# A change to a kernel

A Trainium2 kernel in raw Bass. Each change is traced through the code before it is run; then its result is given, and at the end why.

## The inputs

From the reference program:

~~~python
kernel_name = 'mk_xattn_ffn_d1_seqx_r4_7d5f06'
~~~

The reference program's inputs, by name, type and shape:

~~~text
x: float32 [32, 256, 256]
ctx_1024: float32 [32, 256, 256]
mask_BxS2_bf0: bool [32, 256]
L0_xattn_Wq: float32 [256, 1024]
L0_xattn_Wk: float32 [256, 1024]
L0_xattn_Wv: float32 [256, 1024]
L0_xattn_Wo: float32 [1024, 256]
L0_xattn_bo: float32 [256]
L0_ffn_router_w: float32 [32, 256]
L0_ffn_router_b: float32 [32]
L0_ffn_weights1: float32 [32, 256, 64]
L0_ffn_bias1: float32 [32, 64]
L0_ffn_weights2: float32 [32, 64, 256]
L0_ffn_bias2: float32 [32, 256]
~~~

## The kernel

This version passes the check below. Parts that the changes do not touch are left out, as marked.

~~~python
import numpy as np
import concourse.bass as bass
import concourse.mybir as mybir
F32 = mybir.dt.float32
F32R = mybir.dt.float32r
BF16 = mybir.dt.bfloat16
I32 = mybir.dt.int32
U32 = mybir.dt.uint32
U8 = mybir.dt.uint8
ALU = mybir.AluOpType
ACT = mybir.ActivationFunctionType
AX = mybir.AxisListType
B, N, D, H, DH = 32, 256, 256, 16, 64
INNER = H * DH
E, FH_ = 32, 64
PAIRS = H // 2
STEPS = B * PAIRS
TOK = B * N
PAGE = 128
PAGES = (TOK - (E - 1) + PAGE - 1) // PAGE + (E - 1)
ROW = 260
C_MEAN, C_RSTD, C_ID, C_EXP = 256, 257, 258, 259
GRP = 5
NRT, NFW, NFX, NFO = 24, 3, 4, 8
NFH = 3
NGRP = PAGES // GRP
ROUND = 1.5 * 2.0 ** 23 * PAGE
WARM = 15
PG = 15
FLT_MAX = float(np.finfo(np.float32).max)
EPS = 1e-5
ITEMS = [("v", 1, 0), ("xT", 0, 1), ("v", 2, 0), ("v", 3, 0), None, ("v", 0, 1), ("x2T", 0, -1), None]
AHEAD = 3
SPLIT_ROWS = B - 2
K_LG = 15
SLOTS = 4
NXR = 3
FIRST, LAST = -13, STEPS + 20
def later(b):
    return 5 if b < SPLIT_ROWS - 1 else 2 if b < SPLIT_ROWS else 0
def items_of(i):
    row, k = i // PAIRS, i % PAIRS
    out = []
    if 0 <= i + AHEAD < STEPS:
        out.append(("qk", (i + AHEAD) // PAIRS, (i + AHEAD) % PAIRS))
    if i == -1:
        out.append(("v", 0, 0))
    elif ITEMS[k] and i != -3:
        kind, idx, ahead = ITEMS[k]
        out.append((kind, row + ahead, idx))
    out += [("lg", b, 0) for b in range(B) if i == PAIRS * b + K_LG + later(b)]
    return [it for it in out if 0 <= it[1] < B]
def attention_ffn_kernel(nc, x, ctx, mask, wq, wk, wv, wo, bo, rwt, rb, w1, w2, b1, out):
    from contextlib import ExitStack
# ... lines 55 to 57 left out
    order = [it for i in range(FIRST, LAST) for it in items_of(i)]
    seq = {it: n for n, it in enumerate(order)}
    with ExitStack() as c:
        def sb(name, shape, dt=F32):
            return c.enter_context(nc.sbuf_tensor(name, shape, dt))
        def sem(name):
            return c.enter_context(nc.semaphore(name))
        pages = nc.dram_tensor("pages", [PAGES * PAGE, ROW], F32, kind="Internal").ap()
        pages_g = pages.rearrange("(g p) c -> p g c", p=128)
        with nc.sbuf_tensor("wqkv", [128, 6, 2, INNER], F32R) as WW:
            W = {n: [WW[:, 2 * k + part, :, :] for part in range(2)] for k, n in enumerate("qkv")}
        EW = sb("ew", [128, E, 2 * FH_ + D])
        WO = (sb("woh", [128, PAIRS, D], F32R), sb("wol", [128, PAIRS, D], F32R))
        RWT = sb("rwt", [128, 2, E])
        RB = sb("rb", [128, 2, E])
        BO = sb("bo", [128, 2, D])
# ... lines 74 to 81 left out
        X = sb("x", [128, 2, 2, D])
        CT = sb("ct", [128, 2, 2, N])
        XBO = sb("xbo", [128, 2, 2, D])
        XH = sb("xh", [128, 2, D])
        XT = (sb("xth", [128, 2, 2, N], F32R), sb("xtl", [128, 2, 2, N], F32R))
        CTT = (sb("ctth", [128, 2, 2, N], F32R), sb("cttl", [128, 2, 2, N], F32R))
        QK = sb("qk", [128, SLOTS, 4, N], F32R)
        QK2 = sb("qk2", [128, SLOTS, 2, 2, N], F32R)
        KD = sb("kd", [128, SLOTS, 2, N], F32R)
        V = sb("v", [128, 2, 2, INNER])
        PBT = sb("pbt", [128, 2, 2, 2, 386])
        PB, PT = PBT[:, 0, :, :, :], PBT[:, 1, :, :, :]
        OT = (sb("oth", [128, 2, N], F32R), sb("otl", [128, 2, N], F32R))
        MK = sb("mk", [128, 2, N], U8)
        MF = sb("mf", [128, N])
        MN = sb("mn", [128, N])
        M = sb("m", [128, 2, 384])
        DG = sb("dg", [128, 2, 128])
# ... lines 100 to 105 left out
        XR = sb("xr", [128, NXR, 2, ROW])
        XX = sb("xx", [128, 2, 2, D])
        XH2, X2T = XX[:, 0, :, :], XX[:, 1, :, :]
        LG = sb("lg", [128, 2, E])
        LS = sb("ls", [128, 2, E])
        X2P = sb("x2p", [128, 3, 2, N], BF16)
        RWP = sb("rwp", [128, 2, 3, E], BF16)
        rw_rest = sb("rwrest", [128, 2, E])
        mx8 = sb("mx8", [128, 2, 8])
        ix8 = sb("ix8", [128, 2, 8], U32)
        ixf = sb("ixf", [128, 2])
        OH = sb("oh", [128, 2, E], BF16)
        RK = sb("rk", [128, 2, E])
        cnt = sb("cnt", [128, 2, E])
        lim, off = sb("lim", [128, E]), sb("off", [128, E])
        incl = sb("incl", [128, 2, E])
        pg_d, need_t, lo, pg_nl, pg_D, pg_nD = (sb(n, [128, E]) for n in ("pgd", "need", "lo", "pgnl", "pgD", "pgnD"))
        pg_g, pg_gd, pg_a0, pg_a, pg_s = (sb(n, [128, 2, E]) for n in ("pgg", "pggd", "pga0", "pga", "pgs"))
        adr = sb("adr", [128, 2])
        adri = sb("adri", [128, 2, 2], I32)
        v_flat = V[:, :, :, :].rearrange("p a t n -> p (a t n)")
        pbt_flat = PBT[:, :, :, :, :].rearrange("p k a h n -> p (k a h n)")
        ct_flat = CT[:, :, :, :].rearrange("p a c n -> p (a c n)")
        x_flat = X[:, :, :, :].rearrange("p a t d -> p (a t d)")
        xbo_flat = XBO[:, :, :, :].rearrange("p a t d -> p (a t d)")
        xr_flat = XR[:, :, :, :].rearrange("p a t c -> p (a t c)")
        xx_flat = XX[:, :, :, :].rearrange("p a t d -> p (a t d)")
        def parts(a, n, count, at=0):
            return [a[:, at + j * n:at + (j + 1) * n] for j in range(count)]
        RT = parts(v_flat, ROW, 15) + parts(pbt_flat, ROW, NRT - 15)
        FX = parts(xx_flat, D, 4)
        FXT, FHT = parts(x_flat, D, 2), parts(x_flat, 128, NFH, 2 * D)
        FW = parts(xr_flat, 2 * FH_, NFW)
        B1 = xbo_flat[:, 0:E]
        FO = [MF[:, :], MN[:, :], DG[:, :, :].rearrange("p j n -> p (j n)")] + parts(M[:, :, :].rearrange("p j n -> p (j n)"), D, 3) + parts(XH[:, :, :].rearrange("p t d -> p (t d)"), D, 2)
        PIECES = [("q", 0, 128), ("k", 0, 128), ("q", 128, 512), ("k", 128, 512), ("v", 0, 512), ("q", 512, 1024), ("k", 512, 1024),
                  ("v", 512, 1024), ("o", 0, 4), ("o", 4, 8)]
        STG = [v_flat[:, 0:256], v_flat[:, 256:512], v_flat[:, 512:1280], v_flat[:, 1280:2048], pbt_flat[:, 0:1024], xr_flat[:, 0:1024],
               xx_flat[:, :], pbt_flat[:, 1544:2568], v_flat[:, 2048:3072], v_flat[:, 3072:4096]]
        def piece(k, part):
            n, c0, c1 = PIECES[k]
            if n == "o":
                return STG[k].rearrange("p (c n) -> p c n", n=D), WO[part][:, c0:c1, :]
            return STG[k].rearrange("p (c n) -> p c n", c=2), W[n][part][:, :, c0:c1]
        PS = c.enter_context(nc.psum_tensor("ps", [128, 8, 512], F32))
        B_S, B_PT, B_O, B_WO, B_IT = 0, 2, 4, 5, 6
        B_H, B_Y = 2, 4
        SCORES = ((B_S + 1, 0, 1, 1), (B_S, 0, 0, 0), (B_S, 128, 1, 0), (B_S, N, 0, 1))
        RKP = PS[:, B_O, 320:320 + 3 * E]
        l_w = [sem(f"l_w{k}") for k in range(len(PIECES))]
        l_qk = [sem(f"l_qk{j}") for j in range(SLOTS)]
        l_c = [sem(f"l_c{j}") for j in range(5)]
        l_x, l_ct, l_mk = ([sem(f"{n}{j}") for j in range(2)] for n in ("l_x", "l_ct", "l_mk"))
        l_pre = sem("l_pre")
        w_lo = [sem(f"w_lo{k}") for k in range(len(PIECES))]
        p_s, p_it, p_pt, p_pv, p_wo, p_rk = (sem(n) for n in ("p_s", "p_it", "p_pt", "p_pv", "p_wo", "p_rk"))
        a_w, a_ex, a_pt, a_oh, a_xt, a_ct, a_qk, a_v, a_x2t = (
            sem(n) for n in ("a_w", "a_ex", "a_pt", "a_oh", "a_xt", "a_ct", "a_qk", "a_v", "a_x2t"))
        (v_c, v_mx, v_rc, v_pn, v_ol, v_xt, v_st, v_xh, v_dg, v_x2, v_s2, v_xh2, v_lg, v_oh, v_cn, v_pg, v_ad, v_t, v_ql, v_fx, v_m8, v_mi, v_ex, v_ls) = (
            sem(n) for n in ("v_c", "v_mx", "v_rc", "v_pn", "v_ol", "v_xt", "v_st", "v_xh", "v_dg", "v_x2", "v_s2", "v_xh2",
                             "v_lg", "v_oh", "v_cn", "v_pg", "v_ad", "v_t", "v_ql", "v_fx", "v_m8", "v_mi", "v_ex", "v_ls"))
        g_c, g_rs, g_xb, g_m, g_r2, g_id, g_t, g_kd, g_ct, g_rw, g_p = (
            sem(n) for n in ("g_c", "g_rs", "g_xb", "g_m", "g_r2", "g_id", "g_t", "g_kd", "g_ct", "g_rw", "g_p"))
        g_sc = [[sem(f"g_sc{j}{t}") for t in range(2)] for j in range(NXR)]
        f_rt = [sem(f"f_rt{j}") for j in range(NRT)]
        f_w = [sem(f"f_w{j}") for j in range(3)]
        f_o = [sem(f"f_o{j}") for j in range(NFO)]
        fv_x, fp_t, fa_t, fa_w, fp_h, fa_h, fp_y, fv_o, fv_1 = (
            sem(n) for n in ("fv_x", "fp_t", "fa_t", "fa_w", "fp_h", "fa_h", "fp_y", "fv_o", "fv_1"))
        def waiter(eng):
            seen = {}
            def need(s, n):
                if n > seen.get(s.name, 0):
                    seen[s.name] = n
                    eng.wait_ge(s, n)
            return need
        def evacuated(n):
            if n < 0:
                return []
            kind, b, idx = order[n]
            return {"xT": [(a_xt, b + 1), (v_xt, b + 1)], "qk": [(a_qk, PAIRS * b + idx + 1), (v_ql, PAIRS * b + idx + 1)], "v": [(a_v, 4 * b + idx + 1)],
                    "x2T": [(a_x2t, b + 1)], "lg": [(v_lg, b + 1)]}[kind]
        def flat(a):
            return a.rearrange("p c n -> p (c n)")
        def bank_of(it):
            return B_IT + seq[it] % 2
        def step_of(b, k):
            return PAIRS * b + k + (later(b) if k >= K_LG else 0)
        def jobs(i, k):
            for b in range(B):
                if step_of(b, k) == i:
                    return b
        SPLITS = {-8: (0, 1), -7: (2,), -6: (3,), -2: (4,), -1: (5, 6), 0: (7,), 2: (8,), 4: (9,)}
        DVE_SPLITS = 5
        K_ST1, K_RS1, K_XH = -11, -9, -8
        K_LOAD, K_CT, K_M, K_DG, K_XB = -16, -8, -6, -1, -3
        K_X2, K_RS2, K_XH2, K_RK, K_PG, K_ADDR = 11, 11, 13, 18, 19, 22
        K_SPLIT = 16
        def split_low(eng, need, k):
            need(a_w, k + 1)
            src, hi = piece(k, 0)
            eng.tensor_tensor(piece(k, 1)[1], src, hi.bitcast(F32), ALU.subtract).then_inc(w_lo[k], 1)
        def expert_of(eng, need, j):
            need(f_rt[j % NRT], 16 * (j // NRT + 1))
            return eng.value_load(RT[j % NRT][0:1, C_EXP:C_EXP + 1].bitcast(I32), min_val=0, max_val=E - 1)
        block = c.enter_context(nc.Block())
        @block.sync
        def _(sp):
            need = waiter(sp)
            def load_x(b):
                if b >= 2:
                    need(v_xh, 2 * (b - 1))
                    need(g_xb, b - 1)
                sp.dma_start(X[:, b % 2, :, :], x_v[b]).then_inc(l_x[b % 2], 16)
            def load_context(b):
                if b >= 2:
                    need(g_ct, b - 1)
                sp.dma_start(CT[:, b % 2, :, :], c_v[b]).then_inc(l_ct[b % 2], 16)
            def load_mask(b):
                if b >= 2:
                    need(g_m, 4 * (b - 1))
                sp.dma_start(MK[:, b % 2, :], mask[b].partition_broadcast(128)).then_inc(l_mk[b % 2], 16)
            def load(b):
                load_x(b)
                load_context(b)
                if b >= 2:
                    load_mask(b)
            def spread(i):
                j = i % SLOTS
                need(g_kd, 1)
                need(v_ql, i + 1)
                need(p_s, 2 * (i - SLOTS + 1))
                for h in range(2):
                    own, other = slice(64 * h, 64 * h + 64), slice(64 - 64 * h, 128 - 64 * h)
                    sp.dma_start(QK2[own, j, h, :, :].bitcast(F32), QK[own, j, 0:2, :].bitcast(F32)).then_inc(l_qk[j], 16)
                    sp.dma_start(QK2[other, j, h, :, :].bitcast(F32), QK[own, j, 0:4:3, :].bitcast(F32)).then_inc(l_qk[j], 16)
                    sp.dma_start(KD[own, j, :, 128 * h:128 * h + 128].bitcast(F32), QK[own, j, 1:4:2, 0:128].bitcast(F32)).then_inc(l_qk[j], 16)
            def weights(k):
                n, c0, c1 = PIECES[k]
                src = {"q": wq, "k": wk, "v": wv, "o": wo}[n].rearrange("(c p) n -> p c n", p=128)
                sp.dma_start(piece(k, 0)[0], src[:, c0:c1, :] if n == "o" else src[:, :, c0:c1]).then_inc(l_w[k], 16)
            def constants():
                sp.dma_start(RWT[:, :, :], rwt.rearrange("(c p) e -> p c e", p=128)).then_inc(l_c[2], 16)
                sp.dma_start(RB[:, 0, :], rb.partition_broadcast(128)).then_inc(l_c[3], 16)
                sp.dma_start(RB[:, 1, :], rb.partition_broadcast(128)).then_inc(l_c[4], 16)
            load(0)
            for k in range(2):
                weights(k)
            load_mask(0)
            for k in range(2, 5):
                weights(k)
            load_x(1)
            sp.dma_start(BO[:, 0, :], bo.partition_broadcast(128)).then_inc(l_c[0], 16)
            sp.dma_start(BO[:, 1, :], bo.partition_broadcast(128)).then_inc(l_c[1], 16)
            weights(5)
            weights(6)
            load_context(1)
            weights(7)
            between = {0: (lambda: load_mask(1),), 1: (lambda: weights(8),), 2: (constants,), 3: (lambda: weights(9),)}
            need(g_c, 2)
            for i in range(FIRST, LAST):
                if 0 <= i + AHEAD < STEPS:
                    spread(i + AHEAD)
                    for load_next in between.get(i + AHEAD, ()):
                        load_next()
                b = jobs(i, K_LOAD)
                if b is not None and b >= 2:
                    load(b)
                g = i - 2
                if 0 <= g < NGRP:
                    sp.dma_start(pages_g[:, GRP * g:GRP * g + GRP, :],
                                 pre[:, :].unsqueeze(1).to_broadcast([128, GRP, ROW])).then_inc(l_pre, 16)
            need(p_it, max(seq[("qk", B - 1, PAIRS - 1)], seq[("v", B - 1, 3)]) + 1)
            sp.dma_start(EW[:, :, 0:2 * FH_], w1).then_inc(f_w[0], 16)
            sp.dma_start(EW[0:FH_ + 1, :, 2 * FH_:], w2).then_inc(f_w[1], 16)
            need(v_x2, B)
            sp.dma_start(B1[0:FH_, :], b1).then_inc(f_w[2], 16)
            for j in range(NXR):
                for t in range(2):
                    need(g_sc[j][t], 16 * len(range(j, B, NXR)))
            need(p_pv, STEPS)
            for j in range(PAGES):
                if j >= NRT:
                    need(fv_o, j - NRT + 1)
                    need(f_o[(j - NRT) % NFO], 16 * ((j - NRT) // NFO + 1))
                sp.dma_start(RT[j % NRT], pages[j * PAGE:j * PAGE + PAGE, :]).then_inc(f_rt[j % NRT], 16)
            for j in range(NFO):
                need(f_o[j], 16 * len(range(j, PAGES, NFO)))
        @block.tensor
        def _(pe):
# ... lines 296 to 300 left out
            def product(dst, stat, mov, first, last):
                (sh, sl), (mh, ml) = stat, mov
                pe.matmul(dst, sh, mh, start=first, stop=False)
                pe.matmul(dst, sh, ml, start=False, stop=False)
                return pe.matmul(dst, sl, mh, start=False, stop=last)
            def item(it):
                kind, b, idx = it
                n = seq[it]
                j = b % 2
                bank = PS[:, bank_of(it), :]
# ... lines 311 to 318 left out
                elif kind == "qk":
                    for k in (0, 1) if idx == 0 else (2, 3) if idx < 4 else (5, 6):
                        need(w_lo[k], 1)
                    need(g_ct, b + 1)
                    cols = slice(idx * 128, idx * 128 + 128)
                    for half, w, a in ((1, "k", CTT), (0, "q", XT)):
                        if w == "q":
                            need(a_xt, b + 1)
                        for n, (part, lo) in enumerate(((0, 0), (1, 0), (0, 1))):
                            if w == "q" and lo:
                                need(v_xt, b + 1)
                            for ch in range(2):
                                ins = pe.matmul(bank[:, half * N:half * N + N], W[w][part][:, ch, cols], a[lo][:, j, ch, :],
                                                start=n == 0 and ch == 0, stop=n == 2 and ch == 1)
                elif kind == "v":
                    t, half = idx % 2, idx // 2
                    need(w_lo[4 if half == 0 else 7], 1)
                    need(g_ct, b + 1)
                    for ch in range(2):
                        ins = product(bank, [a[:, j, ch, t * 128:t * 128 + 128] for a in CTT],
                                      [w[:, ch, half * 512:half * 512 + 512] for w in W["v"]], ch == 0, ch == 1)
                elif kind == "x2T":
                    need(v_xh2, 2 * (b + 1))
                    for ch in range(2):
                        for t in range(2):
                            ins = pe.transpose(bank[:, ch * 256 + t * 128:ch * 256 + t * 128 + 128],
                                               XH2[:, t, ch * 128:ch * 128 + 128], ident[:, :])
                elif kind == "lg" and b < SPLIT_ROWS:
                    need(g_rw, 5)
                    need(g_p, 5 * (b + 1))
                    for t in range(2):
                        for ch in range(2):
                            for part in range(3):
                                n = E * (3 - part)
                                ins = pe.matmul(bank[:, t * 3 * E:t * 3 * E + n], X2P[:, part, ch, t * 128:t * 128 + 128],
                                                RWP[:, ch, 0:3 - part, :].rearrange("p c e -> p (c e)"),
                                                start=ch == 0 and part == 0, stop=ch == 1 and part == 2, skip_group_check=True)
                elif kind == "lg":
                    need(l_c[2], 16)
                    need(a_x2t, b + 1)
                    for t in range(2):
                        for ch in range(2):
                            ins = pe.matmul(bank[:, t * E:t * E + E], X2T[:, ch, t * 128:t * 128 + 128], RWT[:, ch, :],
                                            start=ch == 0, stop=ch == 1)
                ins.then_inc(p_it, 1)
            def scores(i):
                j = i % SLOTS
                need(l_qk[j], 96 * (i // SLOTS + 1))
                need(v_mx, 4 * i)
                def second(h, dst):
                    r = slice(64 * h, 64 * h + 64)
                    pe.matmul(dst, QK2[:, j, h, 0, 128:N], QK2[:, j, h, 1, :], start=True, stop=False)
                    return pe.matmul(dst, QK[r, j, 2, 128:N], QK[r, j, 1, :], start=False, stop=True)
                second(1, PS[:, B_S + 1, 0:N]).then_inc(p_s, 1)
                for n, (q, k) in enumerate(((0, 0), (0, 1), (2, 0))):
                    pe.matmul(PS[:, B_S, 0:N], QK[:, j, q, 0:128], KD[:, j, k, :], start=n == 0, stop=n == 2)
                second(0, PS[:, B_S, N:2 * N]).then_inc(p_s, 1)
            def transposes(i):
                for h in range(2):
                    need(v_pn, 4 * i + 3 + h)
                    need(a_pt, 2 * (i - 1) + h + 1)
                    for k in range(3):
                        ins = pe.transpose(PS[:, B_PT + h, k * 128 + k // 2:k * 128 + k // 2 + 128],
                                           PB[:, i % 2, h, k * 128:k * 128 + 128], ident[:, :])
                    ins.then_inc(p_pt, 1)
            def ranks_of(b):
                i = min(step_of(b, K_RK) - 2, STEPS)
                need(v_oh, 2 * (b + 1))
                need(a_oh, i)
                need(v_ol, i)
                pe.matmul(RKP[:, 0:E], tri[:, :], OH[:, 0, :], start=True, stop=True)
                pe.matmul(RKP[:, E:2 * E], tri[:, :], OH[:, 1, :], start=True, stop=False)
                pe.matmul(RKP[:, E:2 * E], ones[:, :], OH[:, 0, :], start=False, stop=True)
                pe.matmul(RKP[:, 2 * E:3 * E], ones[:, :], OH[:, 0, :], start=True, stop=False)
                pe.matmul(RKP[:, 2 * E:3 * E], ones[:, :], OH[:, 1, :], start=False, stop=True).then_inc(p_rk, 1)
            def values(i):
                b, p = divmod(i, PAIRS)
                j = b % 2
                need(a_oh, i)
# ... lines 398 to 400 left out
                need(v_c, 5)
                need(a_v, 4 * b + (2 if p < 4 else 4))
                for k in range(2):
                    for h in range(2):
# ... lines 405 to 408 left out
            def project(i):
                b, p = divmod(i, PAIRS)
                need(w_lo[8 + p // 4], 1)
                need(a_oh, i + 1)
# ... lines 413 to 415 left out
                for t in range(2):
                    (oh, ol), (wh, wl) = [a[:, i % 2, t * 128:t * 128 + 128] for a in OT], [w[:, p, :] for w in WO]
                    dst = PS[:, B_WO, t * D:t * D + D]
                    pe.matmul(dst, oh, wh, start=p == 0 and t == 0, stop=False, skip_group_check=True)
                    pe.matmul(dst, oh, wl, start=False, stop=False, skip_group_check=True)
                    ins = pe.matmul(dst, ol, wh, start=False, stop=p == PAIRS - 1, skip_group_check=True)
                ins.then_inc(p_wo, 1)
            def keep_warm(n):
                need(v_mx, 4 * STEPS)
                for _ in range(n):
                    pe.matmul(PS[:, B_S, :], XT[0][:, 0, 0, 0:128], XT[0][:, 0, :, :], start=True, stop=True)
            for i in range(FIRST, LAST):
# ... lines 428 to 440 left out
                for it in its[-1:]:
                    item(it)
                b = jobs(i, K_RK)
                if b is not None:
                    ranks_of(b)
                if 0 <= i - 2 < STEPS:
# ... lines 447 to 449 left out
            def f_transposes(j):
                need(fv_x, j + 1)
                if j < 2:
                    need(v_mx, 4 * STEPS)
                need(fa_t, j - 1)
                for ch in range(2):
                    ins = pe.transpose(PS[:, j % 2, ch * 128:ch * 128 + 128], FX[j % NFX][:, ch * 128:ch * 128 + 128], ident[:, :])
                ins.then_inc(fp_t, 1)
            experts = {}
            def f_hidden(j):
                need(fa_t, j + 1)
                need(fa_w, j + 1)
                need(fa_h, j - 1)
                for ch in range(2):
                    ins = pe.matmul(PS[0:FH_, B_H + j % 2, 0:128], FW[j % NFW][:, ch * FH_:ch * FH_ + FH_],
                                    FXT[j % 2][:, ch * 128:ch * 128 + 128], start=ch == 0, stop=ch == 1)
                ins.then_inc(fp_h, 1)
            def f_out(j):
                need(f_w[1], 16)
                need(fa_h, j + 1)
                need(fv_o, j - 1)
                pe.matmul(PS[:, B_Y + j % 2, 0:D], FHT[j % NFH][0:FH_ + 1, :],
                          EW[0:FH_ + 1, bass.ds(experts[j], 1), 2 * FH_:].rearrange("p e n -> p (e n)"), start=True, stop=True).then_inc(fp_y, 1)
# ... lines 473 to 478 left out
            for j in range(PAGES + 2):
                if j < PAGES:
                    experts[j] = expert_of(pe, need, j)
                for k, job in enumerate((f_transposes, f_hidden, f_out)):
                    if 0 <= j - k < PAGES:
                        job(j - k)
        @block.scalar
        def _(act):
            need = waiter(act)
            def split(k):
                need(l_w[k], 16)
                src, hi = piece(k, 0)
                act.copy(hi, src).then_inc(a_w, 1)
            def evacuate(it):
                kind, b, idx = it
                if kind == "lg":
                    return
                j = b % 2
                bank = PS[:, bank_of(it), :]
                need(p_it, seq[it] + 1)
                if kind == "xT":
                    act.copy(XT[0][:, j, :, :].rearrange("p c n -> p (c n)"), bank).then_inc(a_xt, 1)
                elif kind == "qk":
                    i = PAIRS * b + idx
                    need(p_s, 2 * (i - SLOTS + 1))
                    act.copy(QK[:, i % SLOTS, 0:2, :].rearrange("p s n -> p (s n)"), bank).then_inc(a_qk, 1)
                elif kind == "v":
                    for k in range(4) if b == 0 else (8, 9):
                        need(w_lo[k], 1)
                    t, half = idx % 2, idx // 2
                    act.copy(V[:, j, t, half * 512:half * 512 + 512], bank).then_inc(a_v, 1)
                else:
                    need(g_p, 5 * min(b, SPLIT_ROWS))
                    act.copy(X2T[:, :, :].rearrange("p c n -> p (c n)"), bank).then_inc(a_x2t, 1)
            def context_high(b):
                need(l_ct[b % 2], 16 * (b // 2 + 1))
                if b >= 2:
                    need(p_it, max(seq[("qk", b - 2, PAIRS - 1)], seq[("v", b - 2, 3)]) + 1)
                act.copy(flat(CTT[0][:, b % 2, :, :]), flat(CT[:, b % 2, :, :])).then_inc(a_ct, 1)
            for i in range(FIRST, LAST):
                its = items_of(i)
                for k in SPLITS.get(i, ()):
                    split(k)
                if i == 0:
                    for it in its:
                        evacuate(it)
                    its = []
                b = jobs(i, K_CT)
                if b is not None:
                    context_high(b)
                if 0 <= i - 3 < STEPS:
# ... lines 530 to 533 left out
                if 0 <= i < STEPS:
                    for n, (_bank, _at, h, qb) in enumerate(SCORES):
                        q = 2 * h + qb
                        need(v_mx, 4 * i + n + 1)
# ... lines 538 to 550 left out
            def f_w1(j):
                need(f_w[0], 16)
                need(fp_h, j - NFW + 1)
                act.copy(FW[j % NFW], EW[:, bass.ds(experts[j], 1), 0:2 * FH_].rearrange("p e n -> p (e n)")).then_inc(fa_w, 1)
            def f_relu(j):
                need(f_w[2], 16)
                need(fp_h, j + 1)
                need(fp_y, j - NFH + 1)
                act.activation(FHT[j % NFH][0:FH_, :], PS[0:FH_, B_H + j % 2, 0:128], ACT.Relu, scale=1.0,
                               bias=B1[0:FH_, bass.ds(experts[j], 1)]).then_inc(fa_h, 1)
            def f_xt(j):
                need(fp_t, j + 1)
                need(fp_h, j - 1)
                act.copy(FXT[j % 2], PS[:, j % 2, 0:D]).then_inc(fa_t, 1)
            need(p_it, len(order))
            need(fv_1, NFH)
            for j in range(NXR):
# ... lines 568 to 578 left out
        def _(dve):
            need = waiter(dve)
            at = [0]
            def chain(ins):
                at[0] += 1
                ins.then_inc(v_t, 1)
                need(v_t, at[0])
# ... lines 586 to 589 left out
            def qk_low(it):
                i = PAIRS * it[1] + it[2]
                need(a_qk, i + 1)
                dve.tensor_tensor(QK[:, i % SLOTS, 2:4, :].rearrange("p s n -> p (s n)"), PS[:, bank_of(it), :],
                                  QK[:, i % SLOTS, 0:2, :].rearrange("p s n -> p (s n)").bitcast(F32), ALU.subtract).then_inc(v_ql, 1)
            def x_low(it):
                b = it[1]
                hi, lo = [flat(t[:, b % 2, :, :]) for t in XT]
                need(a_xt, b + 1)
                dve.tensor_tensor(lo, PS[:, bank_of(it), :], hi.bitcast(F32), ALU.subtract).then_inc(v_xt, 1)
            def stats1(b, t):
                need(l_x[b % 2], 16 * (b // 2 + 1))
                need(g_rs, 2 * b)
                need(v_st, 4 * b)
                need(v_xh, 2 * b)
                dve.bn_stats(st1[:, t, :], X[:, b % 2, t, :]).then_inc(v_st, 1)
            def moments1(b):
                for t in range(2):
                    need(v_st, 4 * b + t + 1)
                    dve.bn_aggr(mv1[:, t, :], st1[:, t, :]).then_inc(v_st, 1)
            def norm1(b):
                need(g_rs, 2 * (b + 1))
                need(v_st, 4 * (b + 1))
                if b >= 1:
                    need(p_it, seq[("xT", b - 1, 0)] + 1)
                for t in range(2):
                    dve.tensor_scalar(XH[:, t, :], X[:, b % 2, t, :], mv1[:, t, 0:1], rs1[:, t:t + 1],
                                      ALU.subtract, ALU.mult).then_inc(v_xh, 1)
            def degenerate(b):
                j = b % 2
                need(g_m, 4 * (b + 1))
                need(v_dg, 3 * b)
                need(v_fx, PAIRS * (b - 1))
                need(v_rc, 3 * PAIRS * (b - 1))
                dve.tensor_tensor_scan(DG[:, j, :], MF[:, 0:128], MF[:, 0:128], 1.0, ALU.mult, ALU.min).then_inc(v_dg, 1)
                dve.tensor_reduce(dgr[:, :], M[:, j, 0:128], AX.X, ALU.max).then_inc(v_dg, 1)
                need(v_dg, 3 * b + 2)
                dve.tensor_scalar(dg4[:, j, :], dgr[:, 0:1].to_broadcast([128, 2]),
                                  -FLT_MAX, float(N - 128), ALU.is_equal, ALU.mult).then_inc(v_dg, 1)
            def masked(i):
                b = i // PAIRS
                need(g_m, 4 * (b + 1))
                need(w_lo[4], 1)
                need(p_pt, 2 * (i - 1))
                need(a_ex, 4 * (i - 1))
                for n, (bank, at, h, qb) in enumerate(SCORES):
                    need(p_s, 2 * i + (n > 0) + 1)
                    q, s, width = 2 * h + qb, slice(qb * 128, 128 + 256 * qb), 128 + 128 * qb
                    dve.tensor_tensor_reduce(out=PB[:, i % 2, h, s], in0=PS[:, bank, at:at + width], in1=M[:, b % 2, s], scale=-0.125,
                                             scalar=FLT_MAX, op0=ALU.add, op1=ALU.min, accum_out=nm[:, i % 2, q:q + 1]).then_inc(v_mx, 1)
            def normalise(i):
                b, j = i // PAIRS, i % 2
                need(a_ex, 4 * i + 4)
                need(v_dg, 3 * (b + 1))
# ... lines 644 to 648 left out
                dve.reciprocal(recs[:, :, 0], sd[:, j, :]).then_inc(v_rc, 1)
                for n, q in enumerate((1, 3, 0, 2)):
                    need(v_rc, 3 * i + (2 if n < 2 else 3))
                    h, qb = q // 2, q % 2
                    buf = PB[:, j, h, qb * 128:128 + 256 * qb]
                    dve.tensor_scalar(buf, buf, rc[:, j, q:q + 1], None, ALU.mult).then_inc(v_pn, 1)
            def mean_rows(k):
                need(p_pv, k + 1)
                need(v_dg, 3 * (k // PAIRS + 1))
                dve.scalar_tensor_tensor(PS[:, B_O, 0:128], DG[:, k // PAIRS % 2, :], PS[:, B_O, N:N + 1], PS[:, B_O, 0:128],
                                         ALU.mult, ALU.add).then_inc(v_fx, 1)
            def o_low(k):
                need(a_oh, k + 1)
                dve.tensor_tensor(OT[1][:, k % 2, :], PS[:, B_O, 0:N], OT[0][:, k % 2, :].bitcast(F32), ALU.subtract).then_inc(v_ol, 1)
            def residual(b):
                j = b % NXR
                need(p_wo, PAIRS * (b + 1))
                need(g_xb, b + 1)
                for t in range(2):
                    need(g_sc[j][t], 16 * (b // NXR))
                need(w_lo[5], 1)
                dve.tensor_tensor(XR[:, j, :, 0:D], PS[:, B_WO, :].rearrange("p (t d) -> p t d", t=2), XBO[:, b % 2, :, :],
                                  ALU.add).then_inc(v_x2, 1)
            def stats2(b):
                need(v_x2, b + 1)
                need(v_s2, 4 * b)
                for t in range(2):
                    dve.bn_stats(st2[:, t, :], XR[:, b % NXR, t, 0:D]).then_inc(v_s2, 1)
            def moments2(b):
                for t in range(2):
                    need(v_s2, 4 * b + t + 1)
                    dve.bn_aggr(XR[:, b % NXR, t, C_MEAN:C_RSTD + 1], st2[:, t, :]).then_inc(v_s2, 1)
            def norm2(b):
                j = b % NXR
                need(g_r2, 2 * (b + 1))
                need(v_s2, 4 * (b + 1))
                if b >= 1:
                    need(p_it, seq[("x2T", b - 1, 0)] + 1)
                need(w_lo[6], 1)
                for t in range(2):
                    dve.tensor_scalar(XH2[:, t, :], XR[:, j, t, 0:D], XR[:, j, t, C_MEAN:C_MEAN + 1], XR[:, j, t, C_RSTD:C_RSTD + 1],
                                      ALU.subtract, ALU.mult).then_inc(v_xh2, 1)
            def logits(b):
                it = ("lg", b, 0)
                need(p_it, seq[it] + 1)
                need(l_c[3], 16)
                need(l_c[4], 16)
                need(v_mi, 2 * b)
                if b < SPLIT_ROWS:
                    need(v_lg, b)
                    dve.tensor_reduce(LS[:, :, :], PS[:, bank_of(it), 0:6 * E].rearrange("p (t c e) -> p t e c", t=2, c=3), AX.X,
                                      ALU.add).then_inc(v_ls, 1)
                    need(v_ls, b + 1)
                    sums = LS[:, :, :]
                else:
                    sums = PS[:, bank_of(it), 0:2 * E].rearrange("p (t e) -> p t e", t=2)
                dve.tensor_tensor(LG[:, :, :], sums, RB[:, :, :], ALU.add).then_inc(v_lg, 1)
            def greatest(b):
                need(v_lg, b + 1)
                for t in range(2):
                    dve.max(mx8[:, t, :], LG[:, t, :]).then_inc(v_m8, 1)
            def expert(b):
                need(v_m8, 2 * (b + 1))
                need(v_ex, 2 * b)
                for t in range(2):
                    dve.max_index(ix8[:, t, :], mx8[:, t, :], LG[:, t, :]).then_inc(v_mi, 1)
            def expert_out(b):
                need(v_mi, 2 * (b + 1))
                need(v_oh, 2 * b)
                dve.tensor_copy(ixf[:, :], ix8[:, :, 0]).then_inc(v_ex, 1)
                dve.tensor_copy(XR[:, b % NXR, :, C_EXP].bitcast(I32), ix8[:, :, 0]).then_inc(v_ex, 1)
            def one_hot(b):
                need(v_ex, 2 * (b + 1))
                need(v_ad, b)
                need(p_rk, b)
                for t in range(2):
                    dve.tensor_scalar(OH[:, t, :], iota[:, :], ixf[:, t:t + 1], None, ALU.is_equal).then_inc(v_oh, 1)
            def ranks(b):
                need(p_rk, b + 1)
                need(p_pv, min(step_of(b, K_RK) - 1, STEPS))
                need(v_cn, 2 * b)
                need(v_pg, PG * b)
                old, new = cnt[:, b % 2, :], cnt[:, (b + 1) % 2, :]
                dve.tensor_tensor(RK[:, :, :], RKP[:, 0:2 * E].rearrange("p (t e) -> p t e", t=2),
                                  old.unsqueeze(1).to_broadcast([128, 2, E]), ALU.add).then_inc(v_cn, 1)
                dve.tensor_tensor(new, RKP[:, 2 * E:3 * E], old, ALU.add).then_inc(v_cn, 1)
            def paged(b, k):
                need(v_pg, PG * b + k)
            def two(a):
                return a[:, :].unsqueeze(1).to_broadcast([128, 2, E])
            def new_rows(b):
                need(v_cn, 2 * b + 2)
                paged(b, 0)
                dve.scalar_tensor_tensor(pg_d[:, :], cnt[:, (b + 1) % 2, :], (PAGE - 1) / 2, lim[:, :], ALU.add, ALU.subtract).then_inc(v_pg, 1)
                dve.tensor_tensor(pg_g[:, :, :], RK[:, :, :], two(lim), ALU.is_ge).then_inc(v_pg, 1)
                dve.tensor_tensor(pg_a0[:, :, :], RK[:, :, :], two(off), ALU.add).then_inc(v_pg, 1)
            def new_pages(b):
                paged(b, 1)
                dve.tensor_scalar(need_t[:, :], pg_d[:, :], ROUND, ROUND, ALU.add, ALU.subtract).then_inc(v_pg, 1)
            def hand_out(b):
                paged(b, 4)
                dve.tensor_tensor_scan(incl[:, b % 2, :], onesf[:, :], need_t[:, :], incl[:, (b + 1) % 2, E - 1:E], ALU.mult, ALU.add).then_inc(v_pg, 1)
                dve.tensor_tensor(pg_nl[:, :], need_t[:, :], lo[:, :], ALU.add).then_inc(v_pg, 1)
            def shift(b):
                paged(b, 6)
                dve.tensor_tensor(pg_D[:, :], incl[:, b % 2, :], pg_nl[:, :], ALU.subtract).then_inc(v_pg, 1)
            def moved(b):
                paged(b, 7)
                dve.tensor_tensor(pg_gd[:, :, :], pg_g[:, :, :], two(pg_D), ALU.mult).then_inc(v_pg, 1)
            def place(b):
                paged(b, 8)
                dve.tensor_tensor(pg_a[:, :, :], pg_a0[:, :, :], pg_gd[:, :, :], ALU.add).then_inc(v_pg, 1)
            def select(b):
                paged(b, 9)
                for t in range(2):
                    dve.tensor_tensor_reduce(out=pg_s[:, t, :], in0=OH[:, t, :], in1=pg_a[:, t, :], scale=1.0, scalar=0.0,
                                             op0=ALU.mult, op1=ALU.add, accum_out=adr[:, t:t + 1]).then_inc(v_pg, 1)
            def addresses(b):
                paged(b, 11)
                if b >= 2:
                    for t in range(2):
                        need(g_sc[(b - 2) % NXR][t], 16 * ((b - 2) // NXR + 1))
                dve.tensor_copy(adri[:, b % 2, :], adr[:, :]).then_inc(v_ad, 1)
                dve.scalar_tensor_tensor(pg_nD[:, :], need_t[:, :], 0.0, pg_D[:, :], ALU.is_gt, ALU.mult).then_inc(v_pg, 1)
                dve.tensor_tensor(lim[:, :], lim[:, :], need_t[:, :], ALU.add).then_inc(v_pg, 1)
            def update(b):
                paged(b, 12)
                dve.tensor_tensor(off[:, :], off[:, :], pg_nD[:, :], ALU.add).then_inc(v_pg, 1)
                dve.tensor_tensor(lo[:, :], pg_nl[:, :], pg_nD[:, :], ALU.add).then_inc(v_pg, 1)
            need(g_c, 13)
            need(v_c, 4)
            FIRSTLY = ((K_PG, ranks),)
            EARLY = ((K_ST1 + 2, moments1), (K_XH, norm1), (K_DG, degenerate),
                     (K_X2, residual), (K_X2, stats2), (K_X2, moments2), (K_XH2, norm2), (K_LG + 1, greatest), (K_LG + 2, expert_out),
                     (K_PG, new_rows), (K_PG + 1, hand_out), (K_PG + 2, moved), (K_PG + 3, select), (K_PG + 4, update))
            LATE = ((K_ST1, lambda b: stats1(b, 0)), (K_ST1 + 1, lambda b: stats1(b, 1)),
                    (K_PG, new_pages), (K_PG + 1, shift), (K_PG + 2, place), (K_PG + 3, addresses),
                    (K_LG, logits), (K_LG + 1, expert), (K_LG + 2, one_hot))
            def run_jobs(i, todo):
                for k, job in todo:
                    b = jobs(i, k)
                    if b is not None:
                        job(b)
            for i in range(FIRST, LAST):
                its = items_of(i)
                for k in SPLITS.get(i, ()):
                    if k < DVE_SPLITS:
                        split_low(dve, need, k)
                if i == 0:
                    qk_low(its[0])
                    its = []
                if i == 1:
                    need(w_lo[7], 1)
                    dve.memset(PT[:, :, :, 385:386], 1.0 / N).then_inc(v_c, 1)
                run_jobs(i, FIRSTLY)
                if 0 <= i - 3 < STEPS:
                    mean_rows(i - 3)
                if 0 <= i < STEPS:
                    masked(i)
                if 0 <= i - 3 < STEPS:
                    o_low(i - 3)
                run_jobs(i, EARLY)
                if 0 <= i < STEPS:
                    normalise(i)
                for it in its:
                    if it[0] == "qk":
                        qk_low(it)
                    elif it[0] == "xT":
                        x_low(it)
                run_jobs(i, LATE)
            def f_norm(j):
                need(f_rt[j % NRT], 16 * (j // NRT + 1))
                need(fp_t, j - NFX + 1)
                r = RT[j % NRT]
                dve.tensor_scalar(FX[j % NFX], r[:, 0:D], r[:, C_MEAN:C_MEAN + 1], r[:, C_RSTD:C_RSTD + 1],
                                  ALU.subtract, ALU.mult).then_inc(fv_x, 1)
            def f_final(j):
                need(fp_y, j + 1)
                need(f_o[j % NFO], 16 * (j // NFO))
                dve.scalar_tensor_tensor(FO[j % NFO], PS[:, B_Y + j % 2, 0:D], 0.0, RT[j % NRT][:, 0:D],
                                         ALU.max, ALU.add).then_inc(fv_o, 1)
            need(p_pv, STEPS)
            for k in range(NFH):
                dve.memset(FHT[k][FH_:FH_ + 1, :], 1.0).then_inc(fv_1, 1)
            for j in range(-NFX + 1, PAGES + 2):
                if 0 <= j + NFX - 1 < PAGES:
                    f_norm(j + NFX - 1)
                if 0 <= j - 2 < PAGES:
                    f_final(j - 2)
        @block.gpsimd
        def _(gp):
            need = waiter(gp)
            at = [0]
            def chain(ins):
                at[0] += 1
                ins.then_inc(g_t, 1)
                need(g_t, at[0])
            done = [0]
            def const(ins):
                done[0] += 1
                ins.then_inc(g_c, 1)
                need(g_c, done[0])
            const(gp.memset(pre[:, :], 0.0))
            const(gp.memset(pre[:, C_ID:C_ID + 1].bitcast(I32), TOK))
            const(gp.memset(ident[:, :], 1.0))
            const(gp.affine_select(ident[:, :], ident[:, :], [[-1, 128]], ALU.is_equal, 0.0, base=0, channel_multiplier=1))
            const(gp.memset(tri[:, :], 1.0))
            const(gp.affine_select(tri[:, :], tri[:, :], [[1, 128]], ALU.is_gt, 0.0, base=0, channel_multiplier=-1))
            const(gp.iota(iota_i[:, :], [[1, E]], base=0, channel_multiplier=0))
            const(gp.tensor_copy(iota[:, :], iota_i[:, :]))
            const(gp.memset(mhalf[:, :], -0.5))
            const(gp.memset(lim[:, :], 0.0))
            const(gp.memset(off[:, :], 0.0))
            const(gp.memset(lo[:, :], 0.0))
            const(gp.memset(onesf[:, :], 1.0))
            def rstd1(b):
                need(v_st, 4 * (b + 1))
                need(v_xh, 2 * b)
                chain(gp.tensor_scalar(ve1[:, :], mv1[:, :, 1], EPS, None, ALU.add))
                gp.tensor_tensor(rs1[:, :], ve1[:, :], mhalf[:, :], ALU.pow).then_inc(g_rs, 2)
                need(g_rs, 2 * (b + 1))
            def context_low(b):
                hi, lo = [flat(t[:, b % 2, :, :]) for t in CTT]
                need(a_ct, b + 1)
                gp.tensor_tensor(lo, flat(CT[:, b % 2, :, :]), hi.bitcast(F32), ALU.subtract).then_inc(g_ct, 1)
            def bf16_parts(sem, done, rest, values, parts):
                for n, part in enumerate(parts):
                    left = rest if n else values
                    gp.tensor_copy(part, left).then_inc(sem, 1)
                    need(sem, done + 2 * n + 1)
                    if n < 2:
                        gp.tensor_tensor(rest, left, part, ALU.subtract).then_inc(sem, 1)
                        need(sem, done + 2 * n + 2)
            def split_router():
                need(l_c[2], 16)
                bf16_parts(g_rw, 0, rw_rest[:, :, :], RWT[:, :, :], [RWP[:, :, n, :] for n in range(3)])
            def split_x2(b):
                if b >= SPLIT_ROWS:
                    return
                need(a_x2t, b + 1)
                if b >= 1:
                    need(p_it, seq[("lg", b - 1, 0)] + 1)
                x2 = flat(X2T[:, :, :])
                bf16_parts(g_p, 5 * b, x2, x2, [flat(X2P[:, n, :, :]) for n in range(3)])
            def x_bias(b):
                need(l_c[0], 16)
                need(l_c[1], 16)
                need(l_x[b % 2], 16 * (b // 2 + 1))
                need(v_x2, b - 1)
                gp.tensor_tensor(XBO[:, b % 2, :, :], X[:, b % 2, :, :], BO[:, :, :], ALU.add).then_inc(g_xb, 1)
            def mask_tile(b):
                j = b % 2
                need(l_mk[j], 16 * (b // 2 + 1))
                need(v_dg, 3 * b)
                need(v_mx, 4 * PAIRS * (b - 1))
                gp.tensor_copy(MF[:, :], MK[:, j, :]).then_inc(g_m, 1)
                need(g_m, 4 * b + 1)
                gp.tensor_scalar(MN[:, :], MF[:, :], -FLT_MAX, None, ALU.mult).then_inc(g_m, 1)
                need(g_m, 4 * b + 2)
                gp.affine_select(M[:, j, 0:128], MN[:, 0:128], [[-1, 128]], ALU.is_ge, -FLT_MAX, base=0,
                                 channel_multiplier=1).then_inc(g_m, 1)
                gp.affine_select(M[:, j, 128:384], MN[:, :], [[-1, 256]], ALU.is_ge, -FLT_MAX, base=128,
                                 channel_multiplier=1).then_inc(g_m, 1)
                need(g_m, 4 * b + 4)
            def rstd2(b):
                j = b % NXR
                need(v_s2, 4 * (b + 1))
                gp.tensor_scalar(ve2[:, :], XR[:, j, :, C_RSTD], EPS, None, ALU.add).then_inc(g_r2, 1)
                need(g_r2, 2 * b + 1)
                gp.tensor_tensor(XR[:, j, :, C_RSTD], ve2[:, :], mhalf[:, :], ALU.pow).then_inc(g_r2, 1)
                gp.iota(XR[:, j, :, C_ID].bitcast(I32), [[128, 2]], base=N * b, channel_multiplier=1).then_inc(g_id, 1)
            def dispatch(b):
                need(v_ad, b + 1)
                need(g_id, b + 1)
                need(l_pre, 16 * NGRP)
                for t in range(2):
                    gp.indirect_dma_start(pages[:, :], bass.IndirectOffsetOnAxis(adri[:, b % 2, t:t + 1], 0), XR[:, b % NXR, t, :], None,
                                          bounds_check=PAGES * PAGE - 1, oob_is_err=False).then_inc(g_sc[b % NXR][t], 16)
            for i in range(FIRST, LAST):
                if i == PAIRS:
                    split_router()
                if i == K_M:
                    gp.memset(KD[:, :, :, :].bitcast(F32), 0.0).then_inc(g_kd, 1)
                for k in SPLITS.get(i, ()):
                    if k >= DVE_SPLITS:
                        split_low(gp, need, k)
                for k, job in ((K_RS1, rstd1), (K_CT, context_low), (K_M, mask_tile), (K_XB, x_bias), (K_RS2, rstd2), (K_SPLIT, split_x2), (K_ADDR, dispatch)):
                    b = jobs(i, k)
                    if b is not None:
                        job(b)
            for j in range(PAGES):
                need(fv_o, j + 1)
                gp.indirect_dma_start(out_v, bass.IndirectOffsetOnAxis(RT[j % NRT][:, C_ID:C_ID + 1].bitcast(I32), 0), FO[j % NFO], None,
                                      bounds_check=TOK - 1, oob_is_err=False).then_inc(f_o[j % NFO], 16)
_OUTS = [((B, N, D), "float32")]
def kernel(x, ctx_1024, mask_BxS2_bf0, L0_xattn_Wq, L0_xattn_Wk, L0_xattn_Wv, L0_xattn_Wo, L0_xattn_bo, L0_ffn_router_w,
           L0_ffn_router_b, L0_ffn_weights1, L0_ffn_bias1, L0_ffn_weights2, L0_ffn_bias2):
    import numpy as _np
    import concourse.bacc as _bacc
    from concourse import mybir as _mybir
    from concourse.bass_utils import run_bass_kernel_spmd as _run
    w1 = _np.asarray(L0_ffn_weights1).reshape(E, 2, 128, FH_).transpose(2, 0, 1, 3).reshape(128, E, 2 * FH_)
    w2 = _np.concatenate([_np.asarray(L0_ffn_weights2), _np.asarray(L0_ffn_bias2)[:, None, :]], 1).transpose(1, 0, 2)
    given = {"x": x, "ctx": _np.asarray(ctx_1024).transpose(0, 2, 1), "mask": mask_BxS2_bf0, "wq": L0_xattn_Wq, "wk": L0_xattn_Wk,
             "wv": L0_xattn_Wv, "wo": L0_xattn_Wo, "bo": L0_xattn_bo, "rwt": _np.asarray(L0_ffn_router_w).T,
             "rb": L0_ffn_router_b, "w1": w1, "w2": w2, "b1": _np.asarray(L0_ffn_bias1).T}
    nc = _bacc.Bacc("TRN2", target_bir_lowering=False, num_devices=1)
    arrays, args = {}, []
    for name, a in given.items():
        a = _np.ascontiguousarray(a)
        arrays[f"in_{name}_dram"] = a
        args.append(nc.dram_tensor(f"in_{name}_dram", a.shape, _mybir.dt.from_np(a.dtype), kind="ExternalInput").ap())
    for i, (shape, dtype) in enumerate(_OUTS):
        args.append(nc.dram_tensor(f"out_{i}_dram", shape, _mybir.dt.from_np(_np.dtype(dtype)), kind="ExternalOutput").ap())
    attention_ffn_kernel(nc, *args)
    r = _run(nc, [arrays], core_ids=[0])
    return r.results[0]["out_0_dram"]
~~~

## The check

Each version is built for the chip and then run in the instruction-level simulator with its race detector on. The run must end, and the outputs must be finite and agree with the reference within bounds. A version can fail by a data race, a semaphore race, a deadlock, NaN or inf, wrong values, a read of memory that it has not written, or a refusal by the build. The simulator fills memory that was never written with NaN and refuses most reads of bytes that still belong to an earlier tile.

## Change 1, to the kernel above

~~~diff
--- before.py
+++ after.py
@@ -200,7 +200,7 @@
         K_ST1, K_RS1, K_XH = -11, -9, -8
         K_LOAD, K_CT, K_M, K_DG, K_XB = -16, -8, -6, -1, -3
         K_X2, K_RS2, K_XH2, K_RK, K_PG, K_ADDR = 11, 11, 13, 18, 19, 22
-        K_SPLIT = 16
+        K_SPLIT = (15, 15, 16, 17, 17)
         def split_low(eng, need, k):
             need(a_w, k + 1)
             src, hi = piece(k, 0)
@@ -882,14 +882,18 @@
             def split_router():
                 need(l_c[2], 16)
                 bf16_parts(g_rw, 0, rw_rest[:, :, :], RWT[:, :, :], [RWP[:, :, n, :] for n in range(3)])
-            def split_x2(b):
-                if b >= SPLIT_ROWS:
-                    return
-                need(a_x2t, b + 1)
-                if b >= 1:
-                    need(p_it, seq[("lg", b - 1, 0)] + 1)
-                x2 = flat(X2T[:, :, :])
-                bf16_parts(g_p, 5 * b, x2, x2, [flat(X2P[:, n, :, :]) for n in range(3)])
+            def split_x2(b, n):
+                if n == 0:
+                    need(a_x2t, b + 1)
+                    if b >= 1:
+                        need(p_it, seq[("lg", b - 1, 0)] + 1)
+                else:
+                    need(g_p, 5 * b + n)
+                x2, part = flat(X2T[:, :, :]), flat(X2P[:, n // 2, :, :])
+                if n % 2:
+                    gp.tensor_tensor(x2, x2, part, ALU.subtract).then_inc(g_p, 1)
+                else:
+                    gp.tensor_copy(part, x2).then_inc(g_p, 1)
             def x_bias(b):
                 need(l_c[0], 16)
                 need(l_c[1], 16)
@@ -932,10 +936,14 @@
                 for k in SPLITS.get(i, ()):
                     if k >= DVE_SPLITS:
                         split_low(gp, need, k)
-                for k, job in ((K_RS1, rstd1), (K_CT, context_low), (K_M, mask_tile), (K_XB, x_bias), (K_RS2, rstd2), (K_SPLIT, split_x2), (K_ADDR, dispatch)):
+                for k, job in ((K_RS1, rstd1), (K_CT, context_low), (K_M, mask_tile), (K_XB, x_bias), (K_RS2, rstd2), (K_ADDR, dispatch)):
                     b = jobs(i, k)
                     if b is not None:
                         job(b)
+                for n, k in enumerate(K_SPLIT):
+                    b, r = divmod(i - k, PAIRS)
+                    if r == 0 and 0 <= b < SPLIT_ROWS:
+                        split_x2(b, n)
             for j in range(PAGES):
                 need(fv_o, j + 1)
                 gp.indirect_dma_start(out_v, bass.IndirectOffsetOnAxis(RT[j % NRT][:, C_ID:C_ID + 1].bitcast(I32), 0), FO[j % NFO], None,
~~~

### Trace

1. The hunks.
- Hunk 1: `K_SPLIT` goes from 16 to `(15, 15, 16, 17, 17)`.
- Hunk 2: `split_x2(b)` becomes `split_x2(b, n)`, one instruction per call. It touches X2T (read, and written in place), X2P parts 0 to 2, semaphore g_p, and waits on a_x2t and p_it.
- Hunk 3: the split leaves the `jobs` list of GpSimd. A new loop after that list uses `divmod(i - k, PAIRS)`, so the split no longer passes through `step_of`.

2. Timing of the new calls. PAIRS = 8. Formerly `step_of(b, 16)` gave 8b + 16 + later(b): 8b+21 for b < 29, and 250 for b = 29. Now n = 0, 1 run at 8b+15, n = 2 at 8b+16, and n = 3, 4 at 8b+17.
- For b = 0, i = 15 gives divmod(0, 8) = (0, 0), so n = 0 and n = 1 run, in that order. i = 16 gives n = 2, and i = 17 gives n = 3 and n = 4.
- For b = 12 the steps are 111, 111, 112, 113, 113.
- For b = 29 they are 247, 247, 248, 249, 249, all below LAST = 276.
- Row 30 would start at 255, but `b < SPLIT_ROWS` stops it, as the old early return did. For negative `i - k`, b is negative and is refused.

Each of rows 0 to 29 therefore gets five calls, in order, once each.

3. Does each n do the right arithmetic? `part = flat(X2P[:, n // 2, :, :])` gives parts 0, 0, 1, 1, 2.
- n = 0: part0 = x2.
- n = 1: x2 = x2 - part0.
- n = 2: part1 = x2.
- n = 3: x2 = x2 - part1.
- n = 4: part2 = x2.

The old `bf16_parts` with rest = values = x2 made the same sequence. Operands, engines and dtypes are unchanged, all in SBUF, so no legality question arises. Values agree.

4. Are the five ordered among themselves? The Trainium skill's GPSIMD page says consecutive Pool instructions are no barrier between the cores, so the semaphore waits must do it. The lines are `need(g_p, 5 * b + n)` for n ≥ 1, and each call increments by 1. For b = 12, g_p holds 60 before n = 0.
- n = 1 waits 61, so the part0 copy has read x2 and written part0 before x2 is overwritten.
- n = 2 waits 62, so the subtraction has landed.
- n = 3 waits 63, so part1 is written and x2 has been read.
- n = 4 waits 64, so the second subtraction has landed.

Every RAW and WAR on X2T and X2P in the chain is closed, whatever other Pool jobs sit between the steps.

5. What about the wait that vanished? The old code ended with `need(g_p, 5b + 5)` on GpSimd after part2. Is anything on GpSimd relying on it? The next user of X2T and X2P there is n = 0 of row b+1. It waits `need(p_it, seq[("lg", b, 0)] + 1)`, and PE's lg(b) began only after `need(g_p, 5 * (b + 1))`. It also waits a_x2t b+2, and the ACT evacuation of that row has `need(g_p, 5 * min(b, SPLIT_ROWS))`. So part2 is complete before row b+1 touches anything, and the value 5(b+1) is reached only by row b's five increments. No increment of a later row can meet an earlier wait.

6. WAR of X2P against lg of the previous row. Only n = 0 waits on p_it; n = 2 and n = 4 write parts 1 and 2 without it. They follow n = 0 on the same sequencer, whose wait had to pass first, and p_it counts lg(b-1) as a completed PE item. That closes parts 1 and 2 as well. For b = 0 there is no earlier reader.

7. X2T against ACT. The first read of x2 is behind `need(a_x2t, b + 1)`. ACT's rewrite for row b+1 waits g_p 5(b+1), after the last read at n = 4. For rows 30 and 31, lg reads X2T directly. ACT's write for row 30 waits g_p 150, the end of row 29. Row 31's write waits p_it of x2T(31) at step 262, issued on PE after lg(30) at step 255, and matmuls complete in program order. This is unchanged.

8. Could moving the wait earlier deadlock? GpSimd now stops at step 8b+15 on a_x2t(b+1) and lg(b-1), before jobs that formerly came first. The PE items are x2T(b) at 8(b+1)+6 = 8b+14 and lg(b-1) at 8b-8+20 = 8b+12. What GpSimd work sits in the window from 8b+15 up to the old 8b+21?
- rstd1(b+3) at 8b+15 is in the list that runs before the split loop, so it is not delayed.
- context_low(b+3) at 8b+16 is first needed by qk(b+3, 0), an item at step 8b+21. That is after x2T(b).
- mask_tile(b+3) at 8b+18 is for scores of steps 8b+24 on.
- dispatch(b-1) is at 22 + 5 + 8(b-1) = 8b+19. Its g_sc is needed by residual(b+2) at 8b+27 and addresses(b+1) at 8b+35.
- rstd2(b+1) at 8b+19 is needed by norm2(b+1) at 8b+21.
- x_bias(b+3) at 8b+21 is needed by later loads and by residual(b+3).

None feeds x2T(b).

9. What x2T(b) does need from GpSimd: norm2(b) on DVE at 8b+13 waits rstd2(b), done at GpSimd step 8b+11. residual(b) waits g_sc of row b-3, dispatched at 8(b-3)+27 = 8b+3. The ACT evacuation waits g_p 5b, finished at 8b+9. Masks and contexts for rows up to b+2 are done at or before 8b+10. All precede 8b+15 in GpSimd's order.

The ACT lines that place the evacuation within its step are left out. ACT's printed waits around steps 8b+14 and 8b+15 are on v_mx of the same step, and masked(8b+15) needs mask_tile(b+1), done at 8b+2. If the evacuation falls one step later, DVE step 8b+16 has norm1(b+3), needing rstd1(b+3), which runs ahead of the split in step 8b+15. No cycle closes.

10. The tail, where later(b) differs. lg(28) is at 244 and its split is at 239 to 241. lg(29) is at 232+15+2 = 249, and GpSimd finishes that split at 249, waiting only on x2T(29) at 246 and lg(28). PE stopping at 249 cannot hold back either. dispatch(28) at 251 comes after. The FX reuse of `xx` starts after the page loads, which wait for the g_sc of all rows. Those follow from logits that consumed g_p = 150.

11. Names: `K_SPLIT` has no other printed user, and `bf16_parts` remains for `split_router`, which runs at i = 8, before the first split. The loop variables n, k, r shadow nothing used afterwards.

12. Weighing. Nothing found fails. The riskiest new access is the in-place subtraction into X2T, together with the part2 write that no longer has a trailing wait. `need(g_p, 5 * b + n)` closes the first. PE's `need(g_p, 5 * (b + 1))`, with the n = 0 wait on lg(b-1), closes the second. The remaining doubt is the unprinted ACT placement, and the margins there look sound. The forecast is a pass.

Verdict before the run: it passes the check (chance of passing: 94 in 100).

### Result

The version passed the check.

## Why change 1 passed

A near version deadlocked:

~~~text
DeadlockException: Deadlock detected!
simulate(): machine quiescent with 29 timeline(s) still parked — deadlock:
  core 0 I-19370: parked on SemWait { wait: SyncWait { sync_type: semaphore, id: 170, ant_name: Some("v_fx"), wait_mode: sem_ge_imm, wait_value: Some(19), wait_reg: None }, receive_overhead_ns: 4 }
  core 0 I-27628: parked on SemWait { wait: SyncWait { sync_type: semaphore, id: 137, ant_name: Some("p_it"), wait_mode: sem_ge_imm, wait_value: Some(42), wait_reg: None }, receive_overhead_ns: 11 }
[cut]
~~~

From that version to this one:

~~~diff
--- before.py
+++ after.py
@@ -201,5 +201,5 @@
         K_LOAD, K_CT, K_M, K_DG, K_XB = -16, -8, -6, -1, -3
         K_X2, K_RS2, K_XH2, K_RK, K_PG, K_ADDR = 11, 11, 13, 18, 19, 22
-        K_SPLIT = (14, 14, 16, 17, 19)
+        K_SPLIT = (15, 15, 16, 17, 17)
         def split_low(eng, need, k):
             need(a_w, k + 1)
@@ -942,6 +942,6 @@
                         job(b)
                 for n, k in enumerate(K_SPLIT):
-                    b = jobs(i, k)
-                    if b is not None and b < SPLIT_ROWS:
+                    b, r = divmod(i - k, PAIRS)
+                    if r == 0 and 0 <= b < SPLIT_ROWS:
                         split_x2(b, n)
             for j in range(PAGES):
~~~

The tightest place is the order of GpSimd's steps across two rows. PE's lg(b) waits `need(g_p, 5 * (b + 1))`, so all five calls of row b must be issued before GpSimd stalls on anything that follows lg(b). Row b+1's n = 0 is such a stall: it waits `a_x2t` for x2T(b+1), which PE issues after lg(b). `b, r = divmod(i - k, PAIRS)` puts row b at 8b+15 to 8b+17 and the next row at 8b+23, with lg(b) at 8b+20 for b < 29.

The near version used `jobs`, whose `step_of` adds `later(b)` only `if k >= K_LG`. Its 14 got nothing; its 16, 17 and 19 got 5. For row 0 the steps were 14, 14, 21, 22, 24; row 1's n = 0 also fell on 22 and, by loop order, ahead of row 0's n = 3. `g_p` therefore could not pass 3, and PE stayed at lg(0), step 20.

Counted through `items_of`, lg(0) has seq 41, so `p_it` ≥ 42 is its completion. The parked waiter is likely DVE's `logits(0)`. `v_fx` ≥ 19 is mean_rows(18), which DVE issues at step 21 behind it; the parked reader is likely ACT, whose line is left out. GpSimd's own entry is not in the part shown. This rule comes from the code; the message fits it.

On a chip. No chip run of this version is shown, and a pass in the simulator leaves that open.

The trace in hindsight. The forecast was right. Steps 2 and 4 carry it: five calls in order, chained by `need(g_p, 5 * b + n)`; steps 8 and 9 rule out the early-stall cycle. Only step 10 sets a split beside its lg, for rows 28 and 29. No step compares 8b+17 with lg(b) at 8b+20 for ordinary rows; the order against the next row's first piece, which is where the near version broke, is in step 9 (8b+9 before 8b+15).

Step 8 is false in one place: "is for scores of steps 8b+24 on". `degenerate(b+3)` needs `g_m` 4(b+4) at 8b+23. That is still after 8b+18, so nothing breaks.

Step 9 rested on the left-out ACT placement; the result settles that doubt for the simulator.

To carry over. When one job is cut into pieces across pipeline steps, compute each piece's step through the real scheduling function, offsets that apply only above a threshold included. Check that a row's last piece is issued before the same queue waits for something that comes after that row's consumer.
